# A change to a kernel

A Trainium2 kernel in raw Bass. Each change is traced through the code before it is run; then its result is given, and at the end why.

## The inputs

From the reference program:

~~~python
kernel_name = 'mk_lm_tower_d1_tok_ids2048_r4_0bc050'
~~~

The reference program's inputs, by name, type and shape:

~~~text
x: int32 [4, 512]
L0_tok_Wq: float32 [4, 512, 128]
L0_tok_Wk: float32 [4, 512, 128]
L0_attn_wq: float32 [512, 512]
L0_attn_wk: float32 [64, 512]
L0_attn_wv: float32 [64, 512]
L0_attn_wo: float32 [512, 512]
L0_attn_bq: float32 [512]
L0_attn_bk: float32 [64]
L0_attn_bv: float32 [64]
L0_ffn_ln1_w: float32 [512]
L0_ffn_ln2_w: float32 [512]
L0_ffn_wq: float32 [512, 2048]
L0_ffn_wk: float32 [512, 512]
L0_ffn_wv: float32 [512, 512]
L0_ffn_wo: float32 [2048, 512]
L0_ffn_qnorm_w: float32 [2048]
L0_ffn_knorm_w: float32 [512]
L0_ffn_router_w: float32 [512, 8]
L0_ffn_router_bias: float32 [8]
L0_ffn_wg: float32 [8, 512, 256]
L0_ffn_wu: float32 [8, 512, 256]
L0_ffn_wd: float32 [8, 256, 512]
~~~

## The kernel

This version passes the check below. Parts that the changes do not touch are left out, as marked.

~~~python
from contextlib import ExitStack
import concourse.bass as bass
import numpy as np
from concourse import mybir
F32 = mybir.dt.float32
F32R = mybir.dt.float32r
I32 = mybir.dt.int32
ALU = mybir.AluOpType
ACT = mybir.ActivationFunctionType
AX_X = mybir.AxisListType.X
P = 128
BATCH, SEQ, D = 4, 512, 512
QT = SEQ // P
DT = D // P
# ... lines 15 to 24 left out
    def sem(self, name):
        return self.ctx.enter_context(self.nc.semaphore(f"{self.stage}_{name}"))
def product(pe, out, a, b, start, stop):
    (a_h, a_l), (b_h, b_l) = a, b
    pe.matmul(out, a_l, b_h, start=start, stop=False)
    pe.matmul(out, a_h, b_l, start=False, stop=False)
    return pe.matmul(out, a_h, b_h, start=False, stop=stop)
def token_stage(nc, H, const, tok_w, ids_dram, pe_dram, iota_dram):
    SCALE = float(TOK_DQK) ** -0.5
    U = BATCH * QT
# ... lines 35 to 37 left out
    LEAD, TURN, APPLY = 6, 3, 1
# ... lines 39 to 46 left out
    with ExitStack() as ctx:
# ... lines 48 to 70 left out
        w_hi, w_lo, ids_ok = m.sem("w_hi"), m.sem("w_lo"), m.sem("ids_ok")
# ... lines 72 to 79 left out
        def x_uses(s):
            w = s + LEAD
# ... lines 82 to 91 left out
        def _(pool):
            def split_weights(n, l):
                pool.wait_ge(w_hi, n)
                pool.tensor_tensor(W_l[:].unsqueeze(1), W[:, bass.ds(l, 1)], W_h[:].unsqueeze(1).bitcast(F32), ALU.subtract)\
                    .then_inc(w_lo, 1)
# ... lines 97 to 110 left out
        def _(pe):
            pe.wait_ge(const_ready, 32)
            def x_use(l, sq, x):
                n = (l * BATCH + sq) * XS + x
                b = sq % BATCH
                if x < DT:
                    pe.wait_ge(enc, l * U + QT * (sq + 1))
                    pe.wait_ge(x_lo, positive(n - 1))
                    for j in range(QT):
                        mm = pe.transpose(X_bank[x % 2][:, bass.ts(j, P)], H[:, b * QT + j, bass.ts(x, P)], ident[:])
                else:
                    pe.wait_ge(w_lo, l + sq // BATCH + 1)
                    pe.wait_ge(x_lo, n - x + DT)
                    c = bass.ts(x - DT, TOK_DQK)
                    for t in range(DT):
                        mm = product(pe, X_bank[x % 2][:], (W_h[:, t, c], W_l[:, t, c]), (ET_h[b % 2][:, t], ET_l[b % 2][:, t]),
                                     t == 0, t == DT - 1)
                mm.then_inc(x_done, 1)
            def score(l, w):
# ... lines 130 to 132 left out
                product(pe, S_bank[w % 2][:, 0:n], (QK_h[b % 2][:, 0, bass.ts(q, P)], QK_l[b % 2][:, 0, bass.ts(q, P)]),
                        (QK_h[b % 2][:, 1, 0:n], QK_l[b % 2][:, 1, 0:n]), True, True).then_inc(s_done, 1)
            def turn(l, w):
                pe.wait_ge(p_done, l * U + w + 1)
                pe.wait_ge(pt_lo, positive(l * U + w - 1))
                for k in range(tile(w) + 1):
                    mm = pe.transpose(T_bank[w % 2][:, bass.ts(k, P)], Pr[:, w % 4, bass.ts(k, P)], ident[:])
                mm.then_inc(pt_done, 1)
            def apply(l, w):
                b, q = sequence(w), tile(w)
                pe.wait_ge(pt_lo, l * U + w + 1)
                pe.wait_ge(enc_lo, l * U + QT * (w // QT + 1))
                pe.wait_ge(enc, l * U + TILES + w - 1)
                pe.wait_ge(enc_hi, l * U + TILES + w - 1)
                for k in range(q + 1):
                    mm = product(pe, O_bank[w % 2][:], (PT_h[w % 4][:, bass.ts(k, P)], PT_l[w % 4][:, bass.ts(k, P)]),
                                 (E_h[:, b * QT + k], E_l[:, b * QT + k]), k == 0, k == q)
                mm.then_inc(pv_done, 1)
            def slot(l, s):
                score(l, s + LEAD)
                for sq, x in x_uses(s):
                    x_use(l, sq, x)
                if s + TURN >= 0:
                    turn(l, s + TURN)
                if s + APPLY >= 0:
                    apply(l, s + APPLY)
            for x in range(XS):
                x_use(0, 0, x)
            for s in range(-LEAD, 0):
# ... lines 162 to 169 left out
        def _(act):
# ... lines 171 to 194 left out
            def slot(l, s):
                if s + TURN >= 0:
                    turned(l, s + TURN)
                for sq, x in x_uses(s):
                    take(l, sq, x)
                if s == NEXT_WEIGHTS:
                    act.wait_ge(x_done, (l + 1) * BATCH * XS)
                    act.copy(W_h[:].unsqueeze(1), W[:, bass.ds((l + 1) % TOK_LAYERS, 1)]).then_inc(w_hi, 1)
                if s >= 0:
                    encoded(l, s)
                exps(l, s + LEAD)
            for x in range(XS):
                take(0, 0, x)
            for s in range(-LEAD, 0):
# ... lines 209 to 214 left out
        def _(dve):
# ... lines 216 to 251 left out
            def slot(l, s):
                mask_scores(l, s + LEAD)
                if s + TURN >= 0:
                    turned(l, s + TURN)
                for sq, x in x_uses(s):
                    take(l, sq, x)
                if s + LEAD - 1 >= 0:
                    invert(l, s + LEAD - 1)
# ... lines 260 to 263 left out
            for s in range(-LEAD, 0):
# ... lines 265 to 268 left out
def attn_project(nc, H, const, Q_jobs, K_jobs, V_jobs, w_dram, b_dram, cos_dram, sin_dram):
    HQ, HKV, DH = 16, 2, 32
    ROT = (HQ + HKV) * DH
    N = ROT + HKV * DH
# ... lines 273 to 275 left out
    NORM, TURN, MULTIPLY, LEAVE = 4, 3, 2, 1
    def positive(n):
        return max(n, 0) if isinstance(n, int) else n
    with ExitStack() as ctx:
# ... lines 280 to 286 left out
        XN = [m.sb(f"XN{i}", [P, D]) for i in range(2)]
# ... lines 288 to 300 left out
        w_in, tabs_in, w_hi, w_lo = m.sem("w_in"), m.sem("tabs_in"), m.sem("w_hi"), m.sem("w_lo")
# ... lines 302 to 321 left out
        def _(pool):
            pool.wait_ge(w_in, 16)
            pool.wait_ge(w_hi, 1)
            pool.tensor_tensor(W_l[:], W[:], W_h[:].bitcast(F32), ALU.subtract).then_inc(w_lo, 1)
            pool.wait_ge(tabs_in, 48)
            def turn(b, n):
# ... lines 328 to 332 left out
                for half in range(2):
                    sn = sin[:, n % QT, bass.ts(half, DH // 2)].unsqueeze(1).to_broadcast([P, HQ + HKV, DH // 2])
# ... lines 335 to 340 left out
        def _(pe):
            pe.wait_ge(const_ready, 32)
            def transposes(b, n):
                pe.wait_ge(ln, (b * QT + n) * 4 + 4)
                pe.wait_ge(xt_lo, positive(b * QT + n - 1))
                for t in range(DT):
                    mm = pe.transpose(X_bank[n % 2][:, bass.ts(t, P)], XN[n % 2][:, bass.ts(t, P)], ident[:])
                mm.then_inc(xt_done, 1)
            def products(b, n):
                pe.wait_ge(w_lo, 1)
                pe.wait_ge(xt_lo, b * QT + n + 1)
                pe.wait_ge(biased, positive((b * QT + n - 1) * 3))
                for bank, lo, hi, done in ((Q_bank, 0, NQ, q_done), (KV_bank, NQ, N, kv_done)):
                    for t in range(DT):
                        mm = product(pe, bank[n % 2][:, 0:hi - lo], (XT_h[n % 2][:, bass.ts(t, P)], XT_l[n % 2][:, bass.ts(t, P)]),
                                     (W_h[:, t, lo:hi], W_l[:, t, lo:hi]), t == 0, t == DT - 1)
                    mm.then_inc(done, 1)
            def slot(b, s):
                if s + TURN >= 0:
                    transposes(b, s + TURN)
# ... lines 361 to 364 left out
        def _(act):
# ... lines 366 to 372 left out
            def slot(b, s):
                if s + TURN >= 0:
                    upper(b, s + TURN)
# ... lines 376 to 382 left out
        def _(dve):
            dve.memset(eps[:], EPS).then_inc(eps_ok, 1)
            dve.wait_ge(tabs_in, 48)
            def h_tile(b, n):
                return H[:, bass.ds(sequence(b, n) * QT + n % QT, 1)].rearrange("p o d -> p (o d)")
# ... lines 388 to 404 left out
            def by_job(x):
                return x.rearrange("p (g c) -> p g c", g=HKV)
            def leave(b, n):
                N_ = b * QT + n
                heads = lambda x: x.rearrange("p (h c) -> p h c", c=DH)
                jobs = bass.ds(sequence(b, n) * HKV, HKV)
# ... lines 411 to 421 left out
                dve.tensor_tensor(heads(rc[:]), heads(r[:]), cos[:, n % QT].unsqueeze(1).to_broadcast([P, HQ + HKV, DH]), ALU.mult)\
                   .then_inc(cosed, 1)
            def rotate(b, n):
                N_ = b * QT + n
                jobs = bass.ds(sequence(b, n) * HKV, HKV)
# ... lines 427 to 430 left out
            def slot(b, s):
                statistics(b, s + NORM)
                if s + TURN >= 0:
                    lower(b, s + TURN)
# ... lines 435 to 440 left out
def attn_attend(nc, H, const, Q_jobs, K_jobs, V_jobs, wo_dram):
    HQ, HKV, DH = 16, 2, 32
    R = HQ // HKV
    SIDE = P // DH
    HALVES = R // SIDE
    SCALE = DH ** -0.5
    JOBS = BATCH * HKV
    U = R * QT
    ident, mask, const_ready = const
    LEAD, TURN = 14, 11
    KEY_TILES = {6: (0,), 7: (1,), 8: (2, 3)}
    O_HI, O_LO = 9, 10
    OUT_TILES = {27: 0, 28: 1, 29: 2, 30: 3}
    EVENTS = [(QT * h - 3, "q", h % R) for h in range(1, R + 1)] + [(U - 2, "k", 0)]
    NE = len(EVENTS)
# ... lines 456 to 458 left out
    with ExitStack() as ctx:
        m = Stage(nc, ctx, "at")
        Wo = m.sb("Wo", [P, HQ // SIDE, D])
        Wo_h = m.sb("Wo_h", [P, HQ // SIDE, D], F32R)
        Wo_l = m.sb("Wo_l", [P, HQ // SIDE, D], F32R)
        q_in = [m.sb(f"q_in{i}", [P, QT, P], F32R) for i in range(2)]
        k_in = m.sb("k_in", [P, QT, P], F32R)
        V = m.sb("V", [P, QT, DH])
# ... lines 467 to 469 left out
        PT = [m.sb(f"PT{i}", [P, SIDE, QT, SEQ]) for i in range(2)]
        O_h = m.sb("O_h", [P, HALVES, SEQ], F32R)
        O_l = m.sb("O_l", [P, HALVES, SEQ], F32R)
# ... lines 473 to 477 left out
        Y_bank = [m.bank(f"Y_bank{i}") for i in range(2)]
        w_in, w_hi, w_lo = m.sem("w_in"), m.sem("w_hi"), m.sem("w_lo")
        q_ready, k_ready, v_ready = m.sem("q_ready"), m.sem("k_ready"), m.sem("v_ready")
        stacked, op_done, op_ready = m.sem("stacked"), m.sem("op_done"), m.sem("op_ready")
        s_done, s_masked, p_done, rden_ok, p_norm = m.sem("s_done"), m.sem("s_masked"), m.sem("p_done"), m.sem("rden_ok"), m.sem("p_norm")
        pt_done, pt_ok, pv_done = m.sem("pt_done"), m.sem("pt_ok"), m.sem("pv_done")
        o_hi, o_lo, wo_done, added = m.sem("o_hi"), m.sem("o_lo"), m.sem("wo_done"), m.sem("added")
# ... lines 485 to 488 left out
        def events(s):
            far, unit = divmod(s + LEAD, U)
# ... lines 491 to 495 left out
        def _(pool):
            def bring(n, job, what, h):
                jobs, rows = (Q_jobs, q_in[h % 2]) if what == "q" else (K_jobs, k_in)
                src = jobs[:, bass.ds(job, 1), :, bass.ts(h, DH)].rearrange("p o j c -> p (o j) c")
# ... lines 500 to 510 left out
            def slot(i, s):
                for e, far, what, h in events(s):
                    before = BEFORE if what == "k" else R if h == 0 else h if h >= 3 else h - 1
                    pool.wait_ge(op_done, positive((i + far) * NE + before))
                    job = i + far + (h == 0)
                    if not isinstance(job, int):
                        job = job % JOBS
                    bring((i + far) * NE + BEFORE + e + 1, job, what, h)
# ... lines 519 to 522 left out
            pool.tensor_tensor(Wo_l[:], Wo[:], Wo_h[:].bitcast(F32), ALU.subtract).then_inc(w_lo, 1)
            for s in range(-LEAD, 0):
                slot(0, s)
            with pool.Fori(0, JOBS) as i:
                pool.wait_ge(pv_done, i * HALVES)
                pool.tensor_copy(V[:].unsqueeze(1), V_jobs[:, bass.ds(i, 1)]).then_inc(v_ready, 1)
# ... lines 529 to 531 left out
        def _(pe):
            pe.wait_ge(const_ready, 32)
            def transposed(src):
                for j in range(QT):
                    mm = pe.transpose(X_bank[:, bass.ts(j, P)], src[:, j].bitcast(F32), ident[:])
                mm.then_inc(op_done, 1)
            def operand(i, e, what, h):
                if what == "k":
                    pe.wait_ge(k_ready, i + 2)
                else:
                    pe.wait_ge(q_ready, i * R + (h or R) + 1)
                pe.wait_ge(op_ready, i * NE + BEFORE + e)
                transposed(k_in if what == "k" else q_in[h % 2])
            def score(i, w):
                h, q = w // QT % R, QT - 1 - w % QT
                n = width(w)
                pe.wait_ge(op_ready, (i + w // U) * NE + BEFORE + h)
                pe.wait_ge(s_masked, positive(i * U + w - 1))
                pe.matmul(S_bank[w % 2][:, 0:n], Q_s[h % 2][:, bass.ts(q, P)], K_s[:, 0:n], start=True, stop=True)\
                  .then_inc(s_done, 1)
            def turn(i, w):
                pe.wait_ge(p_norm, i * U + w + 1)
                pe.wait_ge(pt_ok, positive(i * U + w - 1))
                for k in range(width(w) // P):
                    mm = pe.transpose(T_bank[w % 2][:, bass.ts(k, P)], Pr[w % 4][:, bass.ts(k, P)], ident[:])
                mm.then_inc(pt_done, 1)
            def apply(i, f, k):
                if k == 0:
                    pe.wait_ge(pt_ok, i * U + (f + 1) * SIDE * QT)
                    pe.wait_ge(v_ready, i + 1)
                    pe.wait_ge(o_lo, i * HALVES + f)
                for r in range(SIDE):
                    mm = pe.matmul(O_bank[r * DH:(r + 1) * DH, k * P:], V[:, k], PT[f][:, r, k, k * P:],
                                   start=k == 0, stop=k == QT - 1)
                if k == QT - 1:
                    mm.then_inc(pv_done, 1)
            def out(i, g, j):
                pe.wait_ge(o_lo, i * HALVES + HALVES)
                pe.wait_ge(added, i * QT + max(j - 1, 0))
                for f in range(HALVES):
                    w = bass.ds(g * HALVES + f, 1)
                    mm = product(pe, Y_bank[j % 2][:], (O_h[:, f, bass.ts(j, P)], O_l[:, f, bass.ts(j, P)]),
                                 (Wo_h[:, w].rearrange("p o n -> p (o n)"), Wo_l[:, w].rearrange("p o n -> p (o n)")),
                                 f == 0, f == HALVES - 1)
                mm.then_inc(wo_done, 1)
            def slot(i, g, s):
                score(i, s + LEAD)
                if s + TURN >= 0:
                    turn(i, s + TURN)
                for e, far, what, h in events(s):
                    operand(i + far, e, what, h)
                if s >= 0:
                    f, at = divmod(s, SIDE * QT)
                    for k in KEY_TILES.get(at, ()):
                        apply(i, f, k)
                    if s in OUT_TILES:
                        out(i, g, OUT_TILES[s])
# ... lines 589 to 592 left out
            transposed(k_in)
            for s in range(-LEAD, 0):
                slot(0, 0, s)
            pe.wait_ge(w_lo, 1)
            with pe.Fori(0, BATCH) as b:
                with pe.Fori(0, HKV) as g:
                    for s in range(U):
                        slot(b * HKV + g, g, s)
        @block.scalar
        def _(act):
            def operand(n, what, h):
                act.wait_ge(op_done, n)
# ... lines 605 to 611 left out
            def turned(i, w):
                r, q = w // QT % R, QT - 1 - w % QT
                act.wait_ge(pt_done, i * U + w + 1)
                act.wait_ge(pv_done, i * HALVES + max(w // (SIDE * QT) - 1, 0))
                act.copy(PT[r // SIDE][:, r % SIDE, 0:q + 1, bass.ts(q, P)], T_bank[w % 2][:, 0:P * (q + 1)].rearrange("p (k n) -> p k n", n=P))\
                   .then_inc(pt_ok, 1)
            def slot(i, s):
                if s + TURN >= 0:
                    turned(i, s + TURN)
                for e, far, what, h in events(s):
                    if what == "k":
                        act.wait_ge(s_done, (i + far) * U + U)
                    operand((i + far) * NE + BEFORE + e + 1, what, h)
                if s >= 0 and s % (SIDE * QT) == O_HI:
                    f = s // (SIDE * QT)
                    act.wait_ge(pv_done, i * HALVES + f + 1)
                    act.wait_ge(wo_done, i * QT)
                    act.copy(O_h[:, f], O_bank[:]).then_inc(o_hi, 1)
                exps(i, s + LEAD)
# ... lines 631 to 633 left out
            act.copy(Wo_h[:], Wo[:]).then_inc(w_hi, 1)
            for s in range(-LEAD, 0):
                slot(0, s)
            with act.Fori(0, JOBS) as i:
# ... lines 638 to 640 left out
        def _(dve):
# ... lines 642 to 657 left out
            def slot(i, b, s):
                mask_scores(i, s + LEAD)
                if s >= 0 and s % (SIDE * QT) == O_LO:
                    f = s // (SIDE * QT)
                    dve.wait_ge(o_hi, i * HALVES + f + 1)
                    dve.tensor_tensor(O_l[:, f], O_bank[:], O_h[:, f].bitcast(F32), ALU.subtract).then_inc(o_lo, 1)
                if s + LEAD - 1 >= 0:
                    normalise(i, s + LEAD - 1)
                if s - 1 in OUT_TILES:
                    j = OUT_TILES[s - 1]
                    x = H[:, bass.ds(b * QT + j, 1)].rearrange("p o d -> p (o d)")
                    dve.wait_ge(wo_done, i * QT + j + 1)
                    dve.tensor_tensor(x, Y_bank[j % 2][:], x, ALU.add).then_inc(added, 1)
            for s in range(-LEAD, 0):
                slot(0, 0, s)
            with dve.Fori(0, BATCH) as b:
                with dve.Fori(0, HKV) as g:
                    for s in range(U):
                        slot(b * HKV + g, b, s)
def block_project(nc, H, const, h_dram, q_dram, k_dram, v_dram, w_dram, ln1_dram, norm_dram, cos_dram, sin_dram):
    HQ, HKV, DH, RD = 16, 4, 128, 64
    NQ, NK = HQ * DH, HKV * DH
# ... lines 680 to 685 left out
    with ExitStack() as ctx:
# ... lines 687 to 693 left out
        XN = m.sb("XN", [P, D])
# ... lines 695 to 698 left out
        rc = m.sb("rc", [P, HQ + HKV, RD])
        rs = m.sb("rs", [P, HQ + HKV, RD])
# ... lines 701 to 709 left out
        w_hi, w_lo, tabs_in, saved = m.sem("w_hi"), m.sem("w_lo"), m.sem("tabs_in"), m.sem("saved")
# ... lines 711 to 723 left out
        k_view = k_dram.rearrange("(b g) (j p) n -> b j p g n", b=BATCH, p=P)
        v_view = v_dram.rearrange("(b g) (j p) n -> b j p g n", b=BATCH, p=P)
        @block.sync
        def _(sp):
            for i, c in enumerate(ORDER):
                if i >= 2:
                    sp.wait_ge(w_lo, i - 1)
                sp.dma_start(W[i % 2], w_dram[:, bass.ts(c, D)].rearrange("(t p) n -> p t n", p=P)).then_inc(w_in[i % 2], 16)
# ... lines 732 to 737 left out
            with sp.Fori(0, BATCH) as b:
                for j in range(QT):
# ... lines 740 to 742 left out
                    for view, lo, hi in ((q_view, 0, NQ), (k_view, NQ, ROT), (v_view, ROT, N)):
                        sp.dma_start(view[bass.ds(b, 1), j].rearrange("o p g n -> p (o g) n"),
                                     r[:, lo:hi].rearrange("p (g n) -> p g n", g=HKV)).then_inc(stored[j % 2], 16)
# ... lines 746 to 748 left out
        def _(pool):
            for i, c in enumerate(ORDER):
                w = bass.ts(c, D)
                pool.wait_ge(w_hi, i + 1)
                pool.tensor_tensor(W_l[:, :, w], W[i % 2], W_h[:, :, w].bitcast(F32), ALU.subtract).then_inc(w_lo, 1)
            pool.wait_ge(tabs_in, 64)
            with pool.Fori(0, BATCH) as b:
                for j in range(QT):
# ... lines 757 to 760 left out
                    for half in range(2):
                        sn = sin[:, j, bass.ts(half, RD // 2)].unsqueeze(1).to_broadcast([P, HQ + HKV, RD // 2])
                        pool.tensor_tensor(o[:, :, half], x[:, :, 1 - half], sn, ALU.mult).then_inc(turned, 1)
        @block.tensor
        def _(pe):
            pe.wait_ge(const_ready, 32)
            def transposes(b, j):
                pe.wait_ge(ln, b * (7 * QT) + 7 * j + 7)
                pe.wait_ge(xt_lo, b * QT + (j - 1 if j else 0))
                for t in range(DT):
                    mm = pe.transpose(X_bank[j % 2][:, bass.ts(t, P)], XN[:, bass.ts(t, P)], ident[:])
                mm.then_inc(xt_done, 1)
            def products(b, j, again):
                pe.wait_ge(xt_lo, b * QT + j + 1)
                for i, c in enumerate(ORDER):
                    if not again:
                        pe.wait_ge(w_lo, i + 1)
# ... lines 778 to 781 left out
                    for t in range(DT):
                        mm = product(pe, C_bank[c][:], (XT_h[j % 2][:, bass.ts(t, P)], XT_l[j % 2][:, bass.ts(t, P)]),
                                     (W_h[:, t, bass.ts(c, D)], W_l[:, t, bass.ts(c, D)]), t == 0, t == DT - 1)
                    mm.then_inc(c_done, 1)
# ... lines 786 to 796 left out
        def _(act):
            def halve(i):
                act.wait_ge(w_in[i % 2], 16 * (i // 2 + 1))
                act.copy(W_h[:, :, bass.ts(ORDER[i], D)], W[i % 2]).then_inc(w_hi, 1)
            act.wait_ge(eps_ok, 2)
            def norms(b, j):
                t = bass.ds(b * QT + j, 1)
# ... lines 804 to 850 left out
        def _(dve):
# ... lines 852 to 855 left out
            def norms(b, j):
                x = H[:, bass.ds(b * QT + j, 1)].rearrange("p o d -> p (o d)")
# ... lines 858 to 876 left out
            def leave(b, j):
                r = raw[j % 2]
                dve.wait_ge(stored[j % 2], b * (16 * 3 * QT // 2) + 16 * 3 * (j // 2))
                for i, c in enumerate(ORDER[:5]):
                    w = norm[:, bass.ts(c, D)]
                    dve.wait_ge(squared, b * (5 * QT) + 5 * j + i + 1)
                    if c == 4:
                        dve.wait_ge(k_std, b * QT + j + 1)
                        dve.reciprocal(rstd[:, 3:4], std[:, 3:4]).then_inc(k_inv, 1)
                        dve.wait_ge(k_inv, b * QT + j + 1)
                        dve.scalar_tensor_tensor(out=r[:, bass.ts(c, D)], in0=C_bank[c][:], scalar=rstd[:, 3:4], in1=w,
                                                 op0=ALU.mult, op1=ALU.mult).then_inc(left, 1)
                    else:
                        dve.tensor_tensor(r[:, bass.ts(c, D)], C_bank[c][:], w, ALU.mult).then_inc(left, 1)
                dve.wait_ge(q_std, b * QT + j)
                dve.reduce_sum(ssqs[:], ssq[:], AX_X).then_inc(q_inv, 1)
                cs = cos[:, j].unsqueeze(1).to_broadcast([P, HQ + HKV, RD])
                dve.wait_ge(left, b * (5 * QT) + 5 * j + 5)
                dve.wait_ge(roped, b * QT + j)
                dve.tensor_tensor(rc[:], heads(r), cs, ALU.mult).then_inc(cosed, 1)
                dve.wait_ge(scaled, b * QT + j)
                dve.wait_ge(q_std, b * QT + j + 1)
                dve.reciprocal(rstd[:, 2:3], std[:, 2:3]).then_inc(q_inv, 1)
                dve.wait_ge(cosed, b * QT + j + 1)
                dve.wait_ge(turned, b * (2 * QT) + 2 * j + 2)
                dve.tensor_tensor(heads(r), rc[:], rs[:], ALU.add).then_inc(roped, 1)
            norms(0, 0)
            with dve.Fori(0, BATCH - 1) as b:
                for j in range(QT):
                    norms(b, j + 1)
                    leave(b, j)
            for j in range(QT):
                if j + 1 < QT:
                    norms(BATCH - 1, j + 1)
                leave(BATCH - 1, j)
def block_attend(nc, X1, const, q_dram, k_dram, v_dram, wo_dram):
    HQ, HKV, DH = 16, 4, 128
    R = HQ // HKV
    SCALE = float(DH) ** -0.5
# ... lines 916 to 928 stand in the diff
    PRIOR = (0, 1, 3, 4, 2)
    def positive(n):
        return max(n, 0) if isinstance(n, int) else n
    with ExitStack() as ctx:
        m = Stage(nc, ctx, "ba")
        Wo = [m.sb(f"Wo{i}", [P, R, D]) for i in range(2)]
        Wo_h = m.sb("Wo_h", [P, HQ, D], F32R)
        Wo_l = m.sb("Wo_l", [P, HQ, D], F32R)
        q_in = [m.sb(f"q_in{i}", [P, QT, P]) for i in range(2)]
        k_in = m.sb("k_in", [P, QT, P])
        v_in = m.sb("v_in", [P, QT, P])
        Q_h = [m.sb(f"Q_h{i}", [P, SEQ], F32R) for i in range(2)]
        Q_l = [m.sb(f"Q_l{i}", [P, SEQ], F32R) for i in range(2)]
        K_h, K_l = m.sb("K_h", [P, SEQ], F32R), m.sb("K_l", [P, SEQ], F32R)
        V_h, V_l = m.sb("V_h", [P, QT, P], F32R), m.sb("V_l", [P, QT, P], F32R)
        Pr = [m.sb(f"Pr{i}", [P, SEQ]) for i in range(4)]
        PT_h = [m.sb(f"PT_h{i}", [P, QT, SEQ], F32R) for i in range(2)]
        PT_l = [m.sb(f"PT_l{i}", [P, QT, SEQ], F32R) for i in range(2)]
        O_h = m.sb("O_h", [P, R, SEQ], F32R)
        O_l = m.sb("O_l", [P, R, SEQ], F32R)
        least, den, rden = m.sb("least", [P, 4]), m.sb("den", [P, 4]), m.sb("rden", [P, 4])
        S_bank = [m.bank(f"S_bank{i}") for i in range(2)]
        T_bank = [m.bank(f"T_bank{i}") for i in range(2)]
        O_bank = m.bank("O_bank")
        X_bank = m.bank("X_bank")
        Y_bank = [m.bank(f"Y_bank{i}") for i in range(2)]
        w_in = [m.sem(f"w_in{i}") for i in range(2)]
        w_hi, w_lo = m.sem("w_hi"), m.sem("w_lo")
        q_loaded = [m.sem(f"q_loaded{i}") for i in range(2)]
        k_loaded, v_loaded = m.sem("k_loaded"), m.sem("v_loaded")
        v_hi, v_lo, half_applied = m.sem("v_hi"), m.sem("v_lo"), m.sem("half_applied")
        op_done, op_hi, op_lo = m.sem("op_done"), m.sem("op_hi"), m.sem("op_lo")
# ... lines 961 to 966 stand in the diff
            return P * (QT - w % QT)
        def events(s):
            far, unit = divmod(s + LEAD, U)
            return [(e, far, what, h) for e, (at, what, h) in enumerate(EVENTS) if at == unit]
        def blocked(dram, job, lo, n):
            return dram[bass.ds(job, 1), :, lo:lo + n].rearrange("o (j p) n -> p (o j) n", p=P)
        wo_view = wo_dram.rearrange("(g h p) n -> g p h n", g=HKV, p=P)
        @block.sync
        def _(sp):
            sp.dma_start(q_in[0][:], blocked(q_dram, 0, 0, P)).then_inc(q_loaded[0], 16)
            sp.dma_start(k_in[:], blocked(k_dram, 0, 0, P)).then_inc(k_loaded, 16)
            sp.dma_start(v_in[:], blocked(v_dram, 0, 0, P)).then_inc(v_loaded, 16)
            for g in range(2):
                sp.dma_start(Wo[g][:], wo_view[g]).then_inc(w_in[g], 16)
            def query_load(i, e):
                h = EVENTS[e][2]
# ... lines 983 to 1000 stand in the diff
            def values(i, half):
                w = bass.ts(half, QT // 2)
                pool.wait_ge(v_hi, i * 2 + half + 1)
                pool.tensor_tensor(V_l[:, w], v_in[:, w], V_h[:, w].bitcast(F32), ALU.subtract).then_inc(v_lo, 1)
            for half in range(2):
                values(0, half)
            for g in range(HKV):
                w = bass.ts(g, R)
                pool.wait_ge(w_hi, g + 1)
                pool.tensor_tensor(Wo_l[:, w], Wo[g % 2][:], Wo_h[:, w].bitcast(F32), ALU.subtract).then_inc(w_lo, 1)
            with pool.Fori(0, JOBS) as i:
                for half in range(2):
                    values(i + 1, half)
        @block.tensor
        def _(pe):
            pe.wait_ge(const_ready, 32)
            def transposed(src):
                for j in range(QT):
                    mm = pe.transpose(X_bank[:, bass.ts(j, P)], src[:, j], ident[:])
                mm.then_inc(op_done, 1)
            def operand(i, e, what, h):
                if what == "k":
                    pe.wait_ge(k_loaded, i * 16 + 32)
                else:
                    pe.wait_ge(q_loaded[h % 2], i * 32 + {1: 16, 2: 32, 3: 32, 0: 48}[h])
                pe.wait_ge(op_lo, i * NE + BEFORE + e)
                transposed(k_in if what == "k" else q_in[h % 2])
            def score(i, w):
                h, q = w // QT % R, QT - 1 - w % QT
                n = width(w)
                pe.wait_ge(op_lo, (i + w // U) * NE + BEFORE + h)
                pe.wait_ge(s_masked, positive(i * U + w - 1))
                product(pe, S_bank[w % 2][:, 0:n], (Q_h[h % 2][:, bass.ts(q, P)], Q_l[h % 2][:, bass.ts(q, P)]),
                        (K_h[:, 0:n], K_l[:, 0:n]), True, True).then_inc(s_done, 1)
            def turn(i, w):
                pe.wait_ge(p_norm, i * U + w + 1)
                pe.wait_ge(pt_lo, positive(i * U + w - 1))
                for k in range(width(w) // P):
                    mm = pe.transpose(T_bank[w % 2][:, bass.ts(k, P)], Pr[w % 4][:, bass.ts(k, P)], ident[:])
                mm.then_inc(pt_done, 1)
            def apply(i, hw, k):
                if k == 0:
                    pe.wait_ge(pt_lo, i * U + QT * (hw + 1))
                    pe.wait_ge(o_lo, i * R + hw)
                if k in (0, 2):
                    pe.wait_ge(v_lo, (i + hw // R) * 2 + k // 2 + 1)
                w = slice(k * P, SEQ)
                mm = product(pe, O_bank[:, w], (V_h[:, k], V_l[:, k]), (PT_h[hw % 2][:, k, w], PT_l[hw % 2][:, k, w]),
                             k == 0, k == QT - 1)
                if k == 1:
# ... lines 1051 to 1066 stand in the diff
                    turn(i, s + TURN)
                for e, far, what, h in events(s):
                    operand(i + far, e, what, h)
# ... lines 1070 to 1077 stand in the diff
            pe.wait_ge(op_lo, 1)
            transposed(k_in)
            for s in range(-LEAD, 0):
                slot(0, 0, s)
            with pe.Fori(0, BATCH) as b:
# ... lines 1083 to 1090 stand in the diff
        def _(act):
            def upper(n, what, h):
                act.wait_ge(op_done, n)
                act.copy(halves(what, h)[0], X_bank[:]).then_inc(op_hi, 1)
            def values(i, half):
                w = bass.ts(half, QT // 2)
                act.wait_ge(v_loaded, i * 16 + 16)
                act.wait_ge(pv_done if half else half_applied, i * R)
                act.copy(V_h[:, w], v_in[:, w]).then_inc(v_hi, 1)
            def exps(i, w):
                n = width(w)
                act.wait_ge(s_masked, i * U + w + 1)
                act.wait_ge(rden_ok, positive(i * U + w - 3))
                act.activation(Pr[w % 4][:, 0:n], Pr[w % 4][:, 0:n], ACT.Exp, bias=least[:, w % 4:w % 4 + 1],
                               scale=-1.0, accum_out=den[:, w % 4:w % 4 + 1]).then_inc(p_done, 1)
            def turned(i, w):
                hw, q = w // QT, QT - 1 - w % QT
                act.wait_ge(pt_done, i * U + w + 1)
                act.wait_ge(pv_done, positive(i * R + hw - 1))
                act.copy(PT_h[hw % 2][:, 0:q + 1, bass.ts(q, P)], T_bank[w % 2][:, 0:P * (q + 1)].rearrange("p (k n) -> p k n", n=P))\
                   .then_inc(pt_hi, 1)
            def slot(i, s):
                if s + TURN >= 0:
                    turned(i, s + TURN)
                for e, far, what, h in events(s):
                    if what == "k":
                        act.wait_ge(s_done, (i + far) * U + U)
                    upper((i + far) * NE + BEFORE + e + 1, what, h)
                if s in VALUES:
                    values(i + 1, VALUES[s])
# ... lines 1121 to 1127 stand in the diff
            upper(2, "k", 0)
            for half in range(2):
                values(0, half)
            for s in range(-LEAD, 0):
                slot(0, s)
                if s in RELOADS:
                    g = RELOADS[s]
                    act.wait_ge(w_lo, g - 1)
                    act.dma_start(Wo[g % 2][:], wo_view[g]).then_inc(w_in[g % 2], 16)
                if s in WEIGHTS:
                    g = WEIGHTS[s]
                    act.wait_ge(w_in[g % 2], 16 * (g // 2 + 1))
                    act.copy(Wo_h[:, bass.ts(g, R)], Wo[g % 2][:]).then_inc(w_hi, 1)
            with act.Fori(0, JOBS) as i:
                for s in range(U):
                    slot(i, s)
        @block.vector
        def _(dve):
            def lower(n, what, h):
                hi, lo = halves(what, h)
                dve.wait_ge(op_hi, n)
                dve.tensor_tensor(lo, X_bank[:], hi.bitcast(F32), ALU.subtract).then_inc(op_lo, 1)
            def mask_scores(i, w):
                n = width(w)
                dve.wait_ge(s_done, i * U + w + 1)
                dve.wait_ge(pt_done, positive(i * U + w - 3))
                dve.sem_inc(waited, 1)
                dve.tensor_tensor_reduce(out=Pr[w % 4][:, 0:n], in0=S_bank[w % 2][:, 0:n], in1=mask[:, SEQ - n:SEQ],
                                         scale=-SCALE, scalar=-MASKED, op0=ALU.add, op1=ALU.min,
                                         accum_out=least[:, w % 4:w % 4 + 1]).then_inc(s_masked, 1)
            def normalise(i, w):
                n = width(w)
                one = slice(w % 4, w % 4 + 1)
                dve.wait_ge(p_done, i * U + w + 1)
                dve.reciprocal(rden[:, one], den[:, one]).then_inc(rden_ok, 1)
                dve.wait_ge(rden_ok, i * U + w + 1)
                dve.tensor_scalar(Pr[w % 4][:, 0:n], Pr[w % 4][:, 0:n], rden[:, one], None, ALU.mult).then_inc(p_norm, 1)
            def turned(i, w):
                hw, q = w // QT, QT - 1 - w % QT
                dve.wait_ge(pt_hi, i * U + w + 1)
                to = (slice(None), slice(0, q + 1), bass.ts(q, P))
                dve.tensor_tensor(PT_l[hw % 2][to], T_bank[w % 2][:, 0:P * (q + 1)].rearrange("p (k n) -> p k n", n=P),
                                  PT_h[hw % 2][to].bitcast(F32), ALU.subtract).then_inc(pt_lo, 1)
            def slot(i, b, s):
                mask_scores(i, s + LEAD)
                if s + TURN >= 0:
                    turned(i, s + TURN)
                for e, far, what, h in events(s):
                    lower((i + far) * NE + BEFORE + e + 1, what, h)
                if s + LEAD - 1 >= 0:
                    normalise(i, s + LEAD - 1)
                if s + SPLIT >= 0 and (s + SPLIT) % QT == 0:
# ... lines 1180 to 1187 stand in the diff
            dve.wait_ge(const_ready, 32)
            lower(1, "q", 0)
            lower(2, "k", 0)
            for s in range(-LEAD, 0):
                slot(0, 0, s)
            with dve.Fori(0, BATCH) as b:
                with dve.Fori(0, HKV) as g:
                    for s in range(U):
                        slot(b * HKV + g, b, s)
def route(nc, H, const, h_dram, T_h, T_l, comb, ln2_dram, router_dram, rbias_dram, before_dram):
    E = 8
    TOPK = 2
    RMS_EPS = 1e-6
    ident, _, const_ready = const
    with ExitStack() as ctx:
        m = Stage(nc, ctx, "ro")
        ln2 = m.sb("ln2", [P, D])
        Wr = m.sb("Wr", [P, DT, E])
        rbias = m.sb("rbias", [P, E])
        before = m.sb("before", [P, E, E])
        h_in = [m.sb(f"h_in{j}", [P, D]) for j in range(QT)]
        XN = [m.sb(f"XN{i}", [P, D]) for i in range(2)]
        XT = [m.sb(f"XT{i}", [P, D]) for i in range(2)]
        unused = m.sb("unused", [P, D], mybir.dt.bfloat16)
        eps = m.sb("eps", [P, 1])
        ssx, std, rstd = m.sb("ssx", [P, 1]), m.sb("std", [P, 1]), m.sb("rstd", [P, 1])
        grow, sig, score = m.sb("grow", [P, QT, E]), m.sb("sig", [P, QT, E]), m.sb("score", [P, QT, E])
        above, equal = m.sb("above", [P, QT, E, E]), m.sb("equal", [P, QT, E, E])
        rank, chosen, total = m.sb("rank", [P, QT, E]), m.sb("chosen", [P, QT, E]), m.sb("total", [P, QT])
        X_bank = [m.bank(f"X_bank{i}") for i in range(2)]
        L_bank = m.bank("L_bank")
        tabs_in, eps_ok = m.sem("tabs_in"), m.sem("eps_ok")
# ... lines 1220 to 1229 left out
        def _(sp):
# ... lines 1231 to 1234 left out
            with sp.Fori(0, BATCH) as b:
                for j in range(QT):
                    sp.wait_ge(nrm, b * (NRM * QT))
                    sp.dma_start(h_in[j][:], h_dram[:, bass.ds(b * QT + j, 1)].rearrange("p o d -> p (o d)")).then_inc(h_loaded[j], 16)
# ... lines 1239 to 1241 left out
        def _(pe):
            pe.wait_ge(const_ready, 32)
            pe.wait_ge(tabs_in, 64)
            with pe.Fori(0, BATCH) as b:
                for s in range(QT + 1):
                    if s < QT:
# ... lines 1248 to 1250 left out
                        for t in range(DT):
                            mm = pe.transpose(X_bank[j % 2][:, bass.ts(t, P)], XN[j % 2][:, bass.ts(t, P)], ident[:])
                        mm.then_inc(xt_done, 1)
                    if s >= 1:
# ... lines 1255 to 1259 left out
                        for t in range(DT):
                            mm = pe.matmul(L_bank[:, bass.ts(j, E)], XT[j % 2][:, bass.ts(t, P)], Wr[:, t], start=t == 0, stop=t == DT - 1)
                        mm.then_inc(l_done, 1)
        @block.scalar
        def _(act):
            act.wait_ge(eps_ok, 1)
            with act.Fori(0, BATCH) as b:
                for j in range(QT):
# ... lines 1268 to 1270 left out
                    act.activation(unused[:], H[:, bass.ds(n, 1)].rearrange("p o d -> p (o d)"), ACT.Square, accum_out=ssx[:]).then_inc(squared, 1)
# ... lines 1272 to 1275 left out
                    act.copy(T_h[:, :, bass.ds(n * P, P)], X_bank[j % 2][:].rearrange("p (t n) -> p t n", n=P)).then_inc(xt_hi, 1)
# ... lines 1277 to 1280 left out
        def _(dve):
            dve.memset(eps[:], RMS_EPS).then_inc(eps_ok, 1)
            dve.wait_ge(tabs_in, 64)
            def normalise(b, j):
                n = b * QT + j
                k = b * (NRM * QT) + NRM * j
                x = H[:, bass.ds(n, 1)].rearrange("p o d -> p (o d)")
# ... lines 1288 to 1297 left out
            def lower(b, j):
                n = b * QT + j
                w = bass.ds(n * P, P)
# ... lines 1301 to 1305 left out
            def select(b):
# ... lines 1307 to 1333 left out
                dve.tensor_tensor(comb[:, :, bass.ds(b * QT, QT)].rearrange("p e j -> p j e"), chosen[:],
# ... lines 1335 to 1342 left out
def experts(nc, H, T_h, T_l, comb, out, wg_dram, wu_dram, wd_dram):
    E, I = 8, 256
# ... lines 1345 to 1348 left out
    U = PAIR * CHUNKS
    with ExitStack() as ctx:
# ... lines 1351 to 1363 left out
        Y_bank = [m.bank(f"Y_bank{i}") for i in range(4)]
        w_in, wd_in = [m.sem(f"w_in{i}") for i in range(2)], m.sem("wd_in")
        w_hi, w_lo = m.sem("w_hi"), m.sem("w_lo")
        g_done, u_done, gated, acted, a_hi, a_lo = (m.sem(x) for x in ("g_done", "u_done", "gated", "acted", "a_hi", "a_lo"))
        y_done, added, stored = m.sem("y_done"), m.sem("added"), m.sem("stored")
# ... lines 1369 to 1375 left out
        def _(sp):
            with sp.Fori(0, E + 1) as e:
                sp.wait_ge(w_lo, e * 2)
                for i, w in enumerate((wg_dram, wu_dram)):
                    sp.dma_start(Win[:, :, bass.ts(i, I)], w[bass.ds(e % E, 1)].rearrange("o (t p) i -> p (o t) i", p=P)).then_inc(w_in[i], 16)
                sp.dma_start(Wdin[:], wd_dram[bass.ds(e % E, 1)].rearrange("o (t p) n -> p (o t) n", p=P)).then_inc(wd_in, 16)
            for in_sem in (*w_in, wd_in):
                sp.wait_ge(in_sem, 16 * (E + 1))
            for c in range(CHUNKS):
                sp.wait_ge(added, (E - 1) * TILES + CT * (c + 1))
                sp.dma_start(out[bass.ts(c, 512)].rearrange("(t p) d -> p t d", p=P), H[:, bass.ts(c, CT)]).then_inc(stored, 16)
            sp.wait_ge(stored, 16 * CHUNKS)
        @block.gpsimd
        def _(pool):
            def halve(e, x):
                pool.wait_ge(w_hi, e * 2 + 1)
                pool.tensor_tensor(W_l[x][:], Win[:], W_h[x][:].bitcast(F32), ALU.subtract).then_inc(w_lo, 1)
                pool.wait_ge(w_hi, e * 2 + 2)
                pool.tensor_tensor(Wd_l[x][:], Wdin[:], Wd_h[x][:].bitcast(F32), ALU.subtract).then_inc(w_lo, 1)
# ... lines 1395 to 1428 left out
        def _(dve):
            def accumulate(k, u):
                x, c = u // CHUNKS, u % CHUNKS
                for j in range(CT):
                    t = c * CT + j
                    w = comb[:, bass.ds(k * PAIR + x, 1), t:t + 1].rearrange("p o t -> p (o t)")
                    dve.wait_ge(y_done, k * NY + u * CT + j + 1)
                    dve.scalar_tensor_tensor(out=H[:, t], in0=Y_bank[j][:], scalar=w, in1=H[:, t], op0=ALU.mult, op1=ALU.add).then_inc(added, 1)
# ... lines 1437 to 1447 left out
        def _(pe):
            def gate_up(k, u):
                x, c = u // CHUNKS, u % CHUNKS
                w = bass.ts(c, 512)
                if c == 0:
                    pe.wait_ge(w_lo, k * (2 * PAIR) + 2 * x + 2)
                for i in range(IT):
                    for n, (bank, done, free) in enumerate(((G_bank, g_done, gated), (U_bank, u_done, acted))):
                        pe.wait_ge(free, k * (U * IT) + older(u * IT + i))
                        ic = slice(n * I + i * P, n * I + (i + 1) * P)
                        for t in range(DT):
                            mm = product(pe, bank[i][:], (W_h[x][:, t, ic], W_l[x][:, t, ic]), (T_h[:, t, w], T_l[:, t, w]),
                                         t == 0, t == DT - 1)
                        mm.then_inc(done, 1)
            def down(k, u):
                x = u // CHUNKS
                pe.wait_ge(a_lo, k * (U * IT) + u * IT + IT)
                for j in range(CT):
                    pe.wait_ge(added, k * NY + max(u * CT + j + 1 - CT, 0))
                    for i in range(IT):
                        mm = product(pe, Y_bank[j][:], (A_h[u % 2][:, i, bass.ts(j, P)], A_l[u % 2][:, i, bass.ts(j, P)]),
                                     (Wd_h[x][:, i], Wd_l[x][:, i]), i == 0, i == IT - 1)
                    mm.then_inc(y_done, 1)
# ... lines 1471 to 1476 left out
def bass_lm_tower(nc, ids, tok_w, attn_w, attn_b, attn_wo, ln1, ln2, blk_w, blk_norm, blk_wo, router, rbias, wg, wu, wd,
# ... lines 1478 to 1480 left out
    k_dram = nc.dram_tensor("k_rows", [16, SEQ, 128], F32, kind="Internal").ap()
    v_dram = nc.dram_tensor("v_rows", [16, SEQ, 128], F32, kind="Internal").ap()
    with ExitStack() as ctx:
        H = ctx.enter_context(nc.sbuf_tensor("H", [P, TILES, D], F32))
        ident = ctx.enter_context(nc.sbuf_tensor("ident", [P, P], F32))
# ... lines 1486 to 1499 left out
        block_project(nc, H, const, h_dram, q_dram, k_dram, v_dram, blk_w, ln1, blk_norm, cos64, sin64)
        block_attend(nc, H, const, q_dram, k_dram, v_dram, blk_wo)
        with (nc.sbuf_tensor("T_h", [P, DT, TILES * P], F32R) as T_h, nc.sbuf_tensor("T_l", [P, DT, TILES * P], F32R) as T_l,
# ... lines 1503 to 1557 left out
~~~

## The check

Each version is built for the chip and then run in the instruction-level simulator with its race detector on. The run must end, and the outputs must be finite and agree with the reference within bounds. A version can fail by a data race, a semaphore race, a deadlock, NaN or inf, wrong values, a read of memory that it has not written, or a refusal by the build. The simulator fills memory that was never written with NaN and refuses most reads of bytes that still belong to an earlier tile. The race detector takes semaphore waits and drains, with what follows from them, as order. Queue order serves between TensorE's matmuls and transposes, except in the row-tile case below; on another engine it does not order a compute instruction's write after an earlier compute instruction's read, whatever the distance. It also counts as data races, when nothing orders them, two engines on one PSUM bank and 32-partition quadrant, reads included; two matmuls from different row tiles of one tiling mode into one bank and quadrant; and two Pool instructions in which different Q7 cores both read or both write the same 16 partitions, the cores being counted from each operand's start partition. A wait on an engine's compute instruction covers its earlier compute instructions. Most reads of SBUF or PSUM bytes last written under another tensor's name are refused, padding included.

## Change 1, to the kernel above

~~~diff
--- before.py
+++ after.py
@@ -916,13 +916,15 @@
     JOBS = BATCH * HKV
     U = R * QT
     ident, mask, const_ready = const
-    LEAD, TURN = 13, 10
-    APPLY = 5
-    KEY_TILES = {3: (0,), 0: (1,), 1: (2, 3)}
-    SPLIT = 2
-    VALUES = {9: 0, 10: 1}
-    OUT_TILES = {11: 0, 12: 1, 13: 2, 14: 3}
-    WEIGHTS, RELOADS = {-12: 0, -11: 1, -5: 2, -2: 3}, {-8: 2, -7: 3}
+    LEAD, TURN = 15, 12
+    APPLY = 7
+    KEY_TILES = {1: (0,), 2: (1,), 3: (2, 3)}
+    SPLIT = 4
+    VALUES = {7: 0, 8: 1}
+    OUT = {1: [(0, 0)], 2: [(1, 0)], 3: [(0, 1)], 4: [(1, 1)], 6: [(0, 2)], 7: [(1, 2)], 10: [(0, 3), (1, 3)],
+           11: [(2, 0), (3, 0)], 12: [(2, 1), (3, 1)], 13: [(2, 2), (2, 3)], 14: [(3, 2)], 15: [(3, 3)]}
+    ADD = {10: (0, 1), 14: (2,), 15: (3,)}
+    WEIGHTS, RELOADS = {-14: 0, -13: 1, -9: 2, -6: 3}, {-11: 2, -10: 3}
     EVENTS = [(1, "q", 1), (5, "q", 2), (9, "q", 3), (13, "q", 0), (14, "k", 0)]
     NE = len(EVENTS)
     BEFORE = 2
@@ -961,6 +963,7 @@
         s_done, s_masked, p_done, rden_ok, p_norm = m.sem("s_done"), m.sem("s_masked"), m.sem("p_done"), m.sem("rden_ok"), m.sem("p_norm")
         pt_done, pt_hi, pt_lo, pv_done = m.sem("pt_done"), m.sem("pt_hi"), m.sem("pt_lo"), m.sem("pv_done")
         o_hi, o_lo, wo_done, added = m.sem("o_hi"), m.sem("o_lo"), m.sem("wo_done"), m.sem("added")
+        head_used = m.sem("head_used")
         waited = m.sem("waited")
         block = ctx.enter_context(nc.Block())
         def width(w):
@@ -983,18 +986,23 @@
                 sp.wait_ge(op_done, i * NE + PRIOR[e])
                 job = i if h else i + 1
                 sp.dma_start(q_in[h % 2][:], blocked(q_dram, job % JOBS, h * P, P)).then_inc(q_loaded[h % 2], 16)
+            def key_load(i):
+                sp.wait_ge(op_done, i * NE + PRIOR[4])
+                sp.dma_start(k_in[:], blocked(k_dram, (i + 1) % JOBS, 0, P)).then_inc(k_loaded, 16)
             with sp.Fori(0, JOBS) as i:
                 query_load(i, 0)
                 query_load(i, 1)
-                sp.wait_ge(op_done, i * NE + PRIOR[4])
-                sp.dma_start(k_in[:], blocked(k_dram, (i + 1) % JOBS, 0, P)).then_inc(k_loaded, 16)
+                key_load(i)
+                query_load(i, 2)
                 sp.wait_ge(v_lo, (i + 1) * 2)
                 sp.dma_start(v_in[:], blocked(v_dram, (i + 1) % JOBS, 0, P)).then_inc(v_loaded, 16)
-                query_load(i, 2)
                 query_load(i, 3)
-            for e in range(3):
-                query_load(JOBS, e)
-            for loaded, n in ((k_loaded, JOBS + 1), (v_loaded, JOBS + 1), (q_loaded[0], 2 * JOBS + 2), (q_loaded[1], 2 * JOBS + 2)):
+            query_load(JOBS, 0)
+            query_load(JOBS, 1)
+            key_load(JOBS)
+            query_load(JOBS, 2)
+            query_load(JOBS, 3)
+            for loaded, n in ((k_loaded, JOBS + 2), (v_loaded, JOBS + 1), (q_loaded[0], 2 * JOBS + 3), (q_loaded[1], 2 * JOBS + 2)):
                 sp.wait_ge(loaded, 16 * n)
         @block.gpsimd
         def _(pool):
@@ -1051,16 +1059,19 @@
                     mm.then_inc(half_applied, 1)
                 if k == QT - 1:
                     mm.then_inc(pv_done, 1)
-            def out(i, g, j):
-                pe.wait_ge(w_lo, HKV)
-                pe.wait_ge(o_lo, i * R + R)
-                pe.wait_ge(added, i * QT + max(j - 1, 0))
-                for h in range(R):
-                    w = bass.ds(g * R + h, 1)
-                    mm = product(pe, Y_bank[j % 2][:], (O_h[:, h, bass.ts(j, P)], O_l[:, h, bass.ts(j, P)]),
-                                 (Wo_h[:, w].rearrange("p o n -> p (o n)"), Wo_l[:, w].rearrange("p o n -> p (o n)")),
-                                 h == 0, h == R - 1)
-                mm.then_inc(wo_done, 1)
+            def out(i, g, j, h):
+                if h == 0:
+                    pe.wait_ge(w_lo, HKV)
+                    pe.wait_ge(added, i * QT + max(j - 1, 0))
+                pe.wait_ge(o_lo, i * R + h + 1)
+                w = bass.ds(g * R + h, 1)
+                mm = product(pe, Y_bank[j % 2][:], (O_h[:, h, bass.ts(j, P)], O_l[:, h, bass.ts(j, P)]),
+                             (Wo_h[:, w].rearrange("p o n -> p (o n)"), Wo_l[:, w].rearrange("p o n -> p (o n)")),
+                             h == 0, h == R - 1)
+                if (j, h) == (QT - 1, 0):
+                    mm.then_inc(head_used, 1)
+                if h == R - 1:
+                    mm.then_inc(wo_done, 1)
             def slot(i, g, s):
                 score(i, s + LEAD)
                 if s + TURN >= 0:
@@ -1070,8 +1081,8 @@
                 if s + APPLY >= 0:
                     for k in KEY_TILES.get(s % QT, ()):
                         apply(i, (s + APPLY) // QT, k)
-                if s in OUT_TILES:
-                    out(i, g, OUT_TILES[s])
+                for j, h in OUT.get(s, ()):
+                    out(i, g, j, h)
             pe.wait_ge(q_loaded[0], 16)
             transposed(q_in[0])
             pe.wait_ge(k_loaded, 16)
@@ -1083,8 +1094,6 @@
                 with pe.Fori(0, HKV) as g:
                     for s in range(U):
                         slot(b * HKV + g, g, s)
-            for key_tile in range(1, QT):
-                apply(JOBS - 1, (U - 1 + APPLY) // QT, key_tile)
         def halves(what, h):
             return (Q_h[h % 2][:], Q_l[h % 2][:]) if what == "q" else (K_h[:], K_l[:])
         @block.scalar
@@ -1121,7 +1130,10 @@
                 if s + SPLIT >= 0 and (s + SPLIT) % QT == 0:
                     hw = (s + SPLIT) // QT
                     act.wait_ge(pv_done, i * R + hw + 1)
-                    act.wait_ge(wo_done, (i + hw // R) * QT)
+                    if hw % R == 0:
+                        act.wait_ge(head_used, i + hw // R)
+                    else:
+                        act.wait_ge(wo_done, (i + hw // R) * QT)
                     act.copy(O_h[:, hw % R], O_bank[:]).then_inc(o_hi, 1)
                 exps(i, s + LEAD)
             upper(1, "q", 0)
@@ -1180,8 +1192,7 @@
                     hw = (s + SPLIT) // QT
                     dve.wait_ge(o_hi, i * R + hw + 1)
                     dve.tensor_tensor(O_l[:, hw % R], O_bank[:], O_h[:, hw % R].bitcast(F32), ALU.subtract).then_inc(o_lo, 1)
-                if s - 1 in OUT_TILES:
-                    j = OUT_TILES[s - 1]
+                for j in ADD.get(s, ()):
                     x = X1[:, bass.ds(b * QT + j, 1)].rearrange("p o d -> p (o d)")
                     dve.wait_ge(wo_done, i * QT + j + 1)
                     dve.tensor_tensor(x, Y_bank[j % 2][:], x, ALU.add).then_inc(added, 1)
~~~

### Trace

1. The diff, hunk by hunk.
- Constants: LEAD 13 to 15, TURN 10 to 12, APPLY 5 to 7, and new KEY_TILES, SPLIT, VALUES, OUT, ADD, WEIGHTS and RELOADS. EVENTS, NE and BEFORE stay.
- Semaphores: `head_used` is added.
- SP: `key_load` is factored out, the order of loads changes, the tail gains a key load and a fourth query load, and the final counts change.
- PE `out`: now one call per (j, h) on `Y_bank`, with a per-head `o_lo` wait and a `head_used` increment.
- PE `slot`: loops over OUT.
- PE tail: the trailing `apply` calls are removed.
- ACT split: waits on `head_used` for head 0.
- DVE: adds follow ADD.

2. Attention applies. U = 16, R = 4, JOBS = 16. `apply(i, (s + APPLY) // QT, k)` gives head 0 at s = -7, -6, -5 and head 1 at -3, -2, -1. Inside a job, heads 2, 3, 4, 5 come at 1..3, 5..7, 9..11 and 13..15. Each head gets k = 0, 1, 2, 3 in the same trio, so the old partial last head is gone. That fits the removal of the tail, which carried only key tiles 1..3 of that head and their waits. Head 2 at s = 1 needs `pt_lo` for w = 11, which is turned at s = -1. This closes.

3. Split. `(s + SPLIT) % QT == 0` takes hw = 0 at s = -4, then 1, 2, 3, 4 at s = 0, 4, 8, 12. Each `pv_done` needed comes one slot earlier (-5, -1, 3, 7, 11). The next head's k = 0 waits `o_lo` at `i * R + hw`, which this split provides. Is `O_h[:, 0]` overwritten early at s = 12? Its last reads are (2,0) and (3,0) at s = 11. `head_used` increments on the product of (3,0), and ACT waits for `i + 1`. TensorE matmuls complete in program order, as the Trainium skill says on the tensor engine, so (2,0) is covered too. DVE writes `O_l` after `o_hi`, hence after the same wait. Heads 1..3 wait for all four `wo_done` of the previous job.

4. Output products. Bank 0 carries j = 0 over heads 0..3 (s = 1, 3, 6, 10), then j = 2 (11, 12, 13, 13). Bank 1 carries j = 1 (2, 4, 7, 10), then j = 3 (11, 12, 14, 15). No two groups are open in one bank at once, so no `start` clears the bits of an open group. `wo_done` counts j = 0, 1, 2, 3 in order.
   - The start of j = 2 needs `added` at i * 4 + 1 and j = 3 needs i * 4 + 2; the DVE adds for j = 0 and 1 are in slot 10. j = 0 and 1 wait for i * 4, which is every earlier add.
   - The add in slot 15 waits for PE's slot 15, whose `out` asks only `o_lo` from slot 8. No cycle here.

5. Values and weights. VALUES at s = 7 needs `half_applied` (i + 1) * 4, reached at PE slot 6; at s = 8 it needs `pv_done` (i + 1) * 4, reached at slot 7. Head 4 starts at slot 9 with its `v_lo` waits. Weights 0 and 1 are copied at -14 and -13, reloaded at -11 and -10 after `w_lo` 1 and 2, and copied again at -9 and -6 after `w_in` 32. These close.

6. Loads. Events now follow `divmod(s + 15, 16)`. In the prologue, units 1, 5, 9, 13, 14 fall at s = -14, -10, -6, -2, -1, all with far = 0. In the loop they fall at s = 2, 6, 10, 14, 15, all with far = 1. So operands run up to index 16.
   - Key operand 16 needs `k_loaded` 16 * 16 + 32 = 288 = 18 * 16. SP issues 1 + 16 + 1 = 18.
   - Query 0 of that index needs 16 * 32 + 48 = 35 * 16; SP issues 1 + 32 + 2 = 35. `q_loaded[1]` gets 34.
   - PRIOR thresholds 5i + {0, 1, 2, 3, 4} are met in SP's new order. The value load in between waits for values(i), done near slot 8 of job i - 1, before query load 3 is needed at slot 14.

   The SP side supplies everything.

7. The other wait of the moved key event. ACT's `slot` has
   `if what == "k": act.wait_ge(s_done, (i + far) * U + U)`,
   which demands every score of that job before K is overwritten. Can it always be met? Prologue, s = -1: the wait is for 16. Scores issued are w = 0..14, fifteen of them, and the sixteenth is PE's slot 0 of job 0. PE reaches it without ACT's blocked slot: `score` w = 15 asks only `s_masked` 14 and an earlier `op_lo`. So ACT waits and is released.

8. A middle trip, i = 7, s = 15: s + LEAD = 30, far = 1, unit = 14, and the wait is (8) * 16 + 16 = 144. PE has issued 15 + 8 * 16 = 143 scores by the end of that job. The 144th is slot 0 of job 8. PE's slot 15 needs nothing that ACT issues after this wait, so PE continues and ACT is released. The dependence is always on the next job's first slot.

9. The last trip, i = 15, s = 15: far = 1, and the wait is (16) * 16 + 16 = 272. Scores issued in all: fifteen in the prologue (`range(-LEAD, 0)`) and 16 * 16 = 256 in the loops, giving 271. `s_done` is incremented only in `score`, once per call. After its Fori loops PE has no more slots; the text goes straight on to `def halves`, the two removed lines having been `apply` calls. Could another engine supply the missing increment? None of the printed lines does.

10. Does the old schedule resolve the same count? With LEAD = 13, unit 14 came at s = 1 with far = 0, so the last wait was 15 * 16 + 16 = 256 against 13 + 256 = 269 scores. The lead of 15 pushes the key event into the slot before the final score of its own run-ahead job, and the last job lacks that score. The fault is real rather than a miscount.

11. What follows: ACT stays at `s_done` 272 and never issues `upper(87, "k", 0)`. DVE then stays at `lower(87, ...)`, waiting on `op_hi` 87, so its last normalise and the add of j = 3 do not run. PE and SP can finish, but the stage cannot.

12. Ranking. The stall is certain on every schedule, since the count falls short by one. No unordered access was found: `O_h[:, 0]`, `Y_bank`, V and the load buffers each have a covering wait. The forecast is a hang in the last job of `block_attend`, with ACT waiting for a 272nd score when only 271 are issued.

Verdict before the run: it deadlocks (chance of passing: 3 in 100).

### Result

The version deadlocked.

~~~text
DeadlockException: Deadlock detected!
simulate(): machine quiescent with 8 timeline(s) still parked — deadlock:
  The program has branches, so an instruction said to be still to come may never run.
  Core 0: ACT is stuck at I-7899 (RegisterAlu, just before kernel.py:1103): ba_s_done (Sem205) is 271 and must be >= 272. Everything found on this core that adds to it has run; PE I-7555 (Matmult, kernel.py:31) is the last in program order.
  Core 0: SP is stuck at I-8382 (EventSemaphore, just before kernel.py:1242): barrier_Pool_Activation_PE_DVE_SP_release (Sem97) is 0 and must be >= 1. PL I-8385 (EventSemaphore) would add 4, but comes 1 instruction after I-8384, where PL is stuck; 2 more instructions would add to it.
  Core 0: DVE is stuck at I-8351 (TensorTensor, kernel.py:1161): ba_op_hi (Sem203) is 86 and must be >= 87. ACT I-7753 (TensorCopy, kernel.py:1103) adds 1 on each pass of its loop, and ACT is stuck in that loop at I-7899; 4 more instructions would add to it.
  Core 0: PE is stuck at I-8378 (EventSemaphore): barrier_Pool_Activation_PE_DVE_SP_release (Sem97) is 0 and must be >= 1. PL I-8385 (EventSemaphore) would add 4, but comes 1 instruction after I-8384, where PL is stuck; 2 more instructions would add to it.
  Core 0: PL is stuck at I-8384 (EventSemaphore): barrier_Pool_Activation_PE_DVE_SP_gather (Sem96) is 2 and must be >= 4. SP I-8845 (Drain) would add 1, but c
~~~

## Trying a fix

Step 9 found it: `ba_s_done` 271 against 272 stops ACT; DVE waits for `ba_op_hi` 87 behind it. The key event must follow its job's last score. Unit 15 puts it at s = 0; key operand 16, needed by no score, and its load then go.

~~~diff
--- before.py
+++ after.py
@@ -926,5 +926,5 @@
     ADD = {10: (0, 1), 14: (2,), 15: (3,)}
     WEIGHTS, RELOADS = {-14: 0, -13: 1, -9: 2, -6: 3}, {-11: 2, -10: 3}
-    EVENTS = [(1, "q", 1), (5, "q", 2), (9, "q", 3), (13, "q", 0), (14, "k", 0)]
+    EVENTS = [(1, "q", 1), (5, "q", 2), (9, "q", 3), (13, "q", 0), (15, "k", 0)]
     NE = len(EVENTS)
     BEFORE = 2
@@ -1000,8 +1000,7 @@
             query_load(JOBS, 0)
             query_load(JOBS, 1)
-            key_load(JOBS)
             query_load(JOBS, 2)
             query_load(JOBS, 3)
-            for loaded, n in ((k_loaded, JOBS + 2), (v_loaded, JOBS + 1), (q_loaded[0], 2 * JOBS + 3), (q_loaded[1], 2 * JOBS + 2)):
+            for loaded, n in ((k_loaded, JOBS + 1), (v_loaded, JOBS + 1), (q_loaded[0], 2 * JOBS + 3), (q_loaded[1], 2 * JOBS + 2)):
                 sp.wait_ge(loaded, 16 * n)
         @block.gpsimd
~~~

The last key event now waits for `s_done` 256, with score w = 15 issued first in the same PE slot. It still precedes w = 16, whose `op_lo` wait counts it. Operands end at 86, key loads at 17, and `k_loaded` is asked for 272 at most. The risk is a race in the new output schedule that the stall hid; the printed waits appear to cover it. Chance of passing: 90 in 100.

The patched version passed the check.

The run confirms that the stage ends and shows no race, though not on a chip. The patch cures the fault; the event edit and the dropped load were not tested apart. "The key event must follow its job's last score" is too strong: only the overwrite of K must, and unit 14 passed with `LEAD` 13. In PE's order the key transposes now stand one slot before score w = 16, not two. The change's trailing key load also goes.

## Why change 1 failed

The rule is the code's: ACT's guard `act.wait_ge(s_done, (i + far) * U + U)` asks for every score of the job whose K is about to be replaced, and the last trip has no next slot 0 to supply a missing one. Before the change the key event belonged to the current job, far = 0, and its remaining scores were issued within the same trip.

A chip would hang too: the wait cannot be satisfied, which the Trainium skill's page on hangs lists as a cause.

The trace in hindsight. The forecast was right, for the real cause. Step 9 decided it, step 10 gave the old count correctly, and step 11 foresaw where DVE would stop. The first run confirms that nothing else adds to `ba_s_done`, and that PE and SP get through to the barrier. It could not settle the race suspicions closed in steps 3 to 5, since a run that deadlocks ends before a full check. The patched version leaves those output, split and value schedules as they were, and the check found no race in them and no second fault.

To carry over. When a software pipeline's lead changes, recompute for the last trip every wait whose threshold counts work of a run-ahead job, and compare it with the total increments from prologue, loops and any tail; middle trips can be rescued by a next trip that the last one lacks.
